# A change to a kernel

A Trainium2 kernel in raw Bass. Each change is traced through the code before it is run; then its result is given, and at the end why.

## The inputs

From the reference program:

~~~python
kernel_name = 'mk_xattn_ffn_d1_seqx_r8_0d5e2b'
~~~

The reference program's inputs, by name, type and shape:

~~~text
x: float32 [4, 256, 256]
ctx_512: float32 [4, 256, 64]
L0_xattn_W_k: float32 [64, 64]
L0_xattn_b_k: float32 [64]
L0_xattn_ln_gamma: float32 [256]
L0_xattn_ln_beta: float32 [256]
L0_ffn_router_w: float32 [32, 256]
L0_ffn_router_b: float32 [32]
L0_ffn_gate_w: float32 [32, 192, 256]
L0_ffn_up_w: float32 [32, 192, 256]
L0_ffn_down_w: float32 [32, 256, 192]
L0_ffn_shared_gate_w: float32 [192, 256]
L0_ffn_shared_up_w: float32 [192, 256]
L0_ffn_shared_down_w: float32 [256, 192]
~~~

## The kernel

This version passes the check below. Parts that the changes do not touch are left out, as marked.

~~~python
from contextlib import ExitStack
import concourse.bass as bass
from concourse import mybir
F32 = mybir.dt.float32
BF16 = mybir.dt.bfloat16
I32 = mybir.dt.int32
U32 = mybir.dt.uint32
ALU = mybir.AluOpType
ACT = mybir.ActivationFunctionType
AX = mybir.AxisListType
P = 128
B, S, H = 4, 256, 256
D = 64
NE, TOPK, I = 32, 4, 192
ROUTED_SCALE = 1.8
T = B * S
NT = T // P
TB = S // P
HALF = NT // 2
RSQRT_BITS = 0x5F3759DF
HC = H // P
GU = 2 * I
ROUTES = T * TOPK
PAIRS = NE // 2
PARTS = 4
PART_ROWS = P // PARTS
SPILL_PAIRS = 15
OFTEN = 2
LISTS_AFTER = 9
SPILL_SLOTS = 2 * SPILL_PAIRS * PARTS
TILES = NE + 2 * SPILL_PAIRS
# ... lines 32 to 38 stand in the diff
PACED = 20
PACED_GATES = (1, 1, 2, 2, 3, 3, 4, 5, 6, 6, 7)
FIRST = TOPK
ON_PE = (1, 5, 7)
ON_DVE = (0, 2, 3, 4, 6)
EARLY = 5
PIECES = ((0, 0, 4), (1, 0, 4), (2, 0, 4), (3, 0, 4), (4, 0, 4), (5, 0, 4), (6, 0, 2), (7, 0, 2), (6, 2, 4), (7, 2, 4))
LATE_TILES = NT - EARLY
ADDED = 2 * OFTEN
IDLE_END = 8
BEFORE_ROWS = 4
NEXT = 28
FUSED = GU + NE
SLOT_BITS, TOKEN_BITS = 18, 20
FIRST_ROUTE = 64 * NT * TOPK
ROWS_ON_ACT = (13, 14, 15, 29, 30, 31)
ROWS_ON_DVE = tuple(n for n in range(NT * TOPK) if n not in ROWS_ON_ACT)
EARLY_DOWNS = 4
I0, I1 = 128, 64
BOTH = 2 * I0
UP0 = I0 + 2 * I1
LN_EPS, SIM_EPS = 1e-5, 1e-6
SIM_SCALE = float(H) ** -0.5
def build(nc, x, xT, ctxT, wkT, bk, gamma, beta, w_sh, router_b, w_gu, w_da, w_db, out):
    es = ExitStack()
    with es:
        def sb(name, shape, dt=F32):
            return es.enter_context(nc.sbuf_tensor(name, shape, dt))
        def pb(name):
            return es.enter_context(nc.psum_tensor(name, [P, 512], F32))
        def sem(name):
            return es.enter_context(nc.semaphore(name))
# ... lines 71 to 76 left out
        wdb = sb("wdb", [P, PAIRS + 1, H])
        LAST = NE - 1
        W = HC * GU
        def space(room, first, end):
            at = [first]
            def take(parts, words, dt=F32):
                a = room[0:parts, at[0]:at[0] + words]
                at[0] += words
                assert at[0] <= end
# ... lines 86 to 89 left out
        ctxT_s = scratch(D + 1, T)
        wkT_s = scratch(D + 1, D)
        kvT = scratch(D, B * 2 * S).rearrange("p (b g s) -> p b g s", b=B, g=2)
        kv = scratch(P, NT * D)
        outT = scratch(D, T)
        gam = scratch(D, S)
        bet = scratch(P, S)
        stats = scratch(P, NT * 6).rearrange("p (k s) -> p k s", k=NT)
        ctx_sum = scratch(D + 1, B)
# ... lines 99 to 106 left out
        counts = held(P, (HALF - (EARLY - HALF) + 1) * NE)
        total = counts[:, (HALF - (EARLY - HALF)) * NE:]
# ... lines 109 to 166 left out
        rsum = sb("rsum", [P, NT])
        top = sb("top", [P, NT, 8])
        topi = sb("topi", [P, NT, 8], U32)
        w4 = sb("w4", [P, NT, TOPK])
        wsum = sb("wsum", [P, NT])
        factor = sb("factor", [P, NT * TOPK])
        idx = sb("idx", [P, TILES], I32)
        to = sb("to", [P, TILES], I32)
        slot_ei = sb("slot_ei", [P, 1], I32)
        spills = sb("spills", [P, 1], I32)
        awaited = sb("awaited", [P, 1], I32)
        token_row = sb("token_row", [P, LATE_TILES * P])
        added_token = sb("added_token", [P, ADDED])
        added_weight = sb("added_weight", [P, ADDED])
        too_early = sb("too_early", [P, 1])
        token_weight = weight_i[:, :].bitcast(F32)
        xg = [xn[:, u, :] for u in range(NT)] + [xnT_flat[:, u * H:(u + 1) * H] for u in range(RING - NT)]
        xgT = sb("xgT", [P, 2, HC, P])
        gate = sb("gate", [P, 4 * P])
        sg = gate[:, 0:2 * I].rearrange("p (n i) -> p n i", n=2)
        h = sb("h", [P, 4 * P])
        hT = sb("hT", [P, 4 * P])
        y = sb("y", [P, 4, H])
        act_T = [h, hT]
        landing = wgu[:, 16 * W:16 * W + NC * H].rearrange("p (k c h) -> p k c h", k=NT, c=TOPK)
        ps_x = [pb(f"ps_x{n}") for n in range(2)]
        ps_g = [pb(f"ps_g{n}") for n in range(2)]
        ps_h = [pb(f"ps_h{n}") for n in range(2)]
# ... lines 195 to 201 stand in the diff
        w_slot = [sem(f"w_slot{n}") for n in range(SLOTS)]
        dve_const, pool_const = sem("dve_const"), sem("pool_const")
        ctx_centred, kv_done, kv_copied, kvT_scaled = sem("ctx_centred"), sem("kv_done"), sem("kv_copied"), sem("kvT_scaled")
        oT_done, oT_copied = sem("oT_done"), sem("oT_copied")
        sim_done, sq_done, z_ready, exp_done = sem("sim_done"), sem("sq_done"), sem("z_ready"), sem("exp_done")
        sim_arg, sim_log, sim_guess, row_log, row_guess = (
            sem(n) for n in ("sim_arg", "sim_log", "sim_guess", "row_log", "row_guess"))
        xT_done, xT_copied = sem("xT_done"), sem("xT_copied")
        x2_added, dev_done, rs_ready, x2_ready = sem("x2_added"), sem("dev_done"), sem("rs_ready"), sem("x2_ready")
        logit_done, logit_copied = sem("logit_done"), sem("logit_copied")
        top_ready, wexp_done, rows_in = sem("top_ready"), sem("wexp_done"), sem("rows_in")
        oh_ready, rank_done, rank_read = sem("oh_ready"), sem("rank_done"), sem("rank_read")
        distance_ready, eqr_on_act, factor_ready = sem("distance_ready"), sem("eqr_on_act"), sem("factor_ready")
        values_ready, eqr_ready, idx_done, idx_read = (
            sem(n) for n in ("values_ready", "eqr_ready", "idx_done", "idx_read"))
        spill_values, spill_eqr, spill_idx_done, spill_idx_read, spill_idx_ready = (
# ... lines 218 to 225 stand in the diff
        r_xT, r_xTc, r_gu, r_silu, r_mul, r_hT, r_hTc, r_dn, r_y = (
            sem(n) for n in ("r_xT", "r_xTc", "r_gu", "r_silu", "r_mul", "r_hT", "r_hTc", "r_dn", "r_y"))
        m_gate, m_up, m_silu, m_act = (sem(n) for n in ("m_gate", "m_up", "m_silu", "m_act"))
        gathered = [sem(f"gathered{n}") for n in range(RING)]
        scattered = [sem(f"scattered{n}") for n in range(4)]
        w4_ready, scales_ready, y_summed, summed_out = (
            sem(n) for n in ("w4_ready", "scales_ready", "y_summed", "summed_out"))
        y_in, final, out_done = [sem(f"y_in{n}") for n in range(len(PIECES))], sem("final"), sem("out_done")
        def w_up(e, c):
            return wgu[:, (e * HC + c) * GU:(e * HC + c + 1) * GU]
        def w_up_all(e):
            return wgu[:, e * HC * GU:(e + 1) * HC * GU]
        def w_down0(e):
            return wda[:, e * H:(e + 1) * H]
        def w_down1(e):
            at = e % 2 * I1
            return wdb[at:at + I1, e // 2, :]
        def weight_matrix(k, c):
            at = ON_PE.index(k) * TOPK + c
            return wda[:, 16 * H + at * P:16 * H + (at + 1) * P]
        def added_rows(s):
            at = s % OFTEN * LATE_TILES * P
            if s < OFTEN:
                return wgu[:, 16 * W + NC * H + at:16 * W + NC * H + at + LATE_TILES * P]
            return wsh_flat[:, at:at + LATE_TILES * P]
        def sum_bank(k):
            return ps_x[0] if k == NT - 2 else (ps_h[0], ps_g[1], ps_g[0])[ON_PE.index(k)]
        def spill_slot(s):
# ... lines 254 to 256 left out
            return wdb[at:at + I1, s // 2 % 2 * PARTS + n, :]
        y_flat = y.rearrange("p a h -> p (a h)")
        xgT_flat = xgT.rearrange("p a c t -> p (a c t)")
        shared_h = ([y_flat[:, n * I:(n + 1) * I] for n in range(5)] + [xgT_flat[:, n * I:(n + 1) * I] for n in range(2)]
                    + [h[:, 0:I]])
        shared_hT0 = [hT[:, 2 * n * P:(2 * n + 1) * P] for n in range(2)]
        shared_hT1 = [hT[:, (2 * n + 1) * P:(2 * n + 2) * P] for n in range(2)]
        h_first = [h[:, 0:I0], h[:, I0:2 * I0]]
        h_rest = [h[:, 2 * I0:2 * I0 + I1], h[:, 2 * I0 + I1:2 * I]]
        hT_first = [hT[:, 0:P], hT[:, P:2 * P]]
        hT_rest = [hT[0:I1, 2 * P:3 * P], hT[I1:2 * I1, 2 * P:3 * P]]
        def sim_bank(k):
            return (ps_x, ps_g, ps_h, ps_y)[k // 2][k % 2]
        fused_bank = [ps_g[0], ps_g[1], ps_h[0], ps_h[1], ps_y[0], ps_y[1], ps_g[0], ps_g[1]]
        shared_sums = [bank[:, half * H:(half + 1) * H] for half in range(2) for bank in (ps_y[0], ps_y[1], ps_g[0], ps_g[1])]
        sum_order = (0, 4, 1, 5, 2, 6, 3, 7)
        def kvT_bank(b):
            return sim_bank(HALF + b)[0:D, 0:S]
        def kv_bank(b):
            return sim_bank(HALF + b)[:, S:S + TB * D]
        def oT_bank(b):
            return sim_bank(HALF + b)[0:D, 0:S]
        block = es.enter_context(nc.Block())
        @block.sync
        def _(sp):
            xv = x.rearrange("(k p) h -> p k h", p=P)
            sp.dma_start(ctxT_s[0:D, :], ctxT).then_inc(ctx_in, 16)
            sp.dma_start(wkT_s[0:D, :], wkT).then_inc(ctx_in, 16)
            sp.dma_start(wkT_s[D:D + 1, :], bk).then_inc(ctx_in, 16)
# ... lines 286 to 294 stand in the diff
            by_pair = w_db[:, 0:NE * H].rearrange("i (m t h) -> i m t h", t=2, h=H)
            def load_group(g):
                a, b, done = g * GROUP, (g + 1) * GROUP, w_group[g]
                sp.dma_start(wgu[:, a * HC * GU:b * HC * GU], w_gu[:, a * HC * GU:b * HC * GU]).then_inc(done, 16)
                sp.dma_start(wda[:, a * H:b * H], w_da[:, a * H:b * H]).then_inc(done, 16)
                for t in range(2):
                    sp.dma_start(wdb[t * I1:(t + 1) * I1, a // 2:b // 2, :], by_pair[:, a // 2:b // 2, t, :]).then_inc(done, 16)
            sp.dma_start(w_down0(SHARED), w_da[:, SHARED * H:(SHARED + 1) * H]).then_inc(w_shared, 16)
            sp.dma_start(w_down1(SHARED), w_db[:, SHARED * H:(SHARED + 1) * H]).then_inc(w_shared, 16)
            for g in range(BEFORE_ROWS):
                load_group(g)
            rv = rows_d[1:T + 1, :].rearrange("(p k) h -> p k h", p=P)
            sp.dma_start(rows_d[0:1, :], x[0:1, :]).then_inc(rows_in, 16)
            for n in range(2):
                sp.wait_ge(x2_ready, 4 * n + 4)
                sp.dma_start(rv[:, 4 * n:4 * n + 4, :], xn[:, 4 * n:4 * n + 4, :]).then_inc(rows_in, 16)
            for g in range(BEFORE_ROWS, PACED // GROUP):
                load_group(g)
            def load_late(e):
                done = w_pair[(e - PACED) // 2]
                sp.dma_start(w_up_all(e), w_gu[:, e * HC * GU:(e + 1) * HC * GU]).then_inc(done, 16)
                sp.dma_start(w_down0(e), w_da[:, e * H:(e + 1) * H]).then_inc(done, 16)
                sp.dma_start(w_down1(e), w_db[:, e * H:(e + 1) * H]).then_inc(done, 16)
            sp.wait_ge(gathered[1], 16)
            yv = y_d[0:ROUTES, :].rearrange("(p k c) h -> p k c h", p=P, c=TOPK)
            for k in range(EARLY, NT):
                sp.dma_start(yv[:, k, :, :], wide[:, :].bitcast(F32).unsqueeze(1).to_broadcast([P, TOPK, H])).then_inc(zeroed, 16)
            sp.wait_ge(w4_ready, 1)
            sp.dma_start(w_d[0:ROUTES, :].rearrange("(p n) o -> p (n o)", p=P), w4.rearrange("p k c -> p (k c)")).then_inc(w_table, 16)
            sp.dma_start(w_d[ROUTES:ROUTES + TILES * P, :].rearrange("(t p) o -> t (p o)", p=P),
                         wide[0:TILES, 0:2 * P].bitcast(F32)).then_inc(w_table, 16)
# ... lines 326 to 344 left out
            def spill_loads(first, end):
                for q in range(first, end):
# ... lines 347 to 351 left out
            sp.wait_ge(spill_idx_ready, 1)
            load_late(LAST)
            spill_loads(1, OFTEN)
            with sp.If(n_pairs > OFTEN):
                spill_loads(OFTEN, SPILL_PAIRS)
            n_awaited = nc.sync.value_load(awaited[0:1, 0:1], min_val=0, max_val=SPILL_PAIRS)
            for u in range(4):
                sp.wait_ge(scattered[u], ((n_awaited * 2 + (2 * PAIRS + 3 - u)) >> 2) * 16)
            for n, (k, c, d) in enumerate(PIECES):
                sp.dma_start(landing[:, k, c:d, :], yv[:, k, c:d, :]).then_inc(y_in[n], 16)
            for u in range(RING):
                sp.wait_ge(gathered[u], (2 * (PAIRS + OFTEN) + RING - 1 - u) // RING * 16)
            ov = out.rearrange("(k p) h -> p k h", p=P)
            for q in range(4):
                last = 2 * q + 1
                sp.wait_ge(final, sum(k <= last for k in ON_DVE))
                sp.wait_ge(summed_out, sum(k <= last for k in ON_PE))
                sp.dma_start(ov[:, 2 * q:2 * q + 2, :], xres[:, 2 * q:2 * q + 2, :]).then_inc(out_done, 16)
            sp.wait_ge(out_done, 64)
        @block.gpsimd
        def _(pool):
            g = nc.gpsimd
            g.memset(ident[:, :], 0.0).then_inc(pool_step, 1)
            g.memset(lower[:, :], 1.0).then_inc(pool_step, 1)
            g.memset(ones[:, :], 1.0)
            pool.wait_ge(pool_step, 2)
            g.affine_select(out=ident[:, :], in_=ident[:, :], compare_op=ALU.not_equal, fill=1.0,
                            base=0, pattern=[[-1, P]], channel_multiplier=1)
            g.affine_select(out=lower[:, :], in_=lower[:, :], compare_op=ALU.is_gt, fill=0.0,
                            base=0, pattern=[[1, P]], channel_multiplier=-1)
            g.iota(iota_f[:, :], pattern=[[1, P]], base=0, channel_multiplier=0, allow_small_or_imprecise_dtypes=True)
            g.iota(iota_b[:, :], pattern=[[1, P]], base=0, channel_multiplier=0, allow_small_or_imprecise_dtypes=True)
            g.iota(pcol[:, :], pattern=[[0, 1]], base=0, channel_multiplier=1, allow_small_or_imprecise_dtypes=True)
            g.iota(dummy[:, :], pattern=[[P, TILES]], base=ROUTES + FIRST_ROUTE, channel_multiplier=1, allow_small_or_imprecise_dtypes=True)
            g.iota(token_row[:, :], pattern=[[1, LATE_TILES], [NT, P]], base=1 + EARLY, channel_multiplier=0, allow_small_or_imprecise_dtypes=True)
            g.iota(weight_i[:, :], pattern=[[0, 1]], base=64 << 23, channel_multiplier=1 << 23)
            g.memset(wide[:, :], 0.0).then_inc(pool_const, 1)
            pool.wait_ge(pool_const, 1)
            g.tensor_scalar(factor[:, :], iota_f[:, 0:NC], 1.0 / NC, 1.0, ALU.mult, ALU.add).then_inc(factor_ready, 1)
# ... lines 391 to 397 stand in the diff
                    pool.wait_ge(r_xT, j - RING + 1)
                g.indirect_dma_start(xg[j % RING], None, rows_d, bass.IndirectOffsetOnAxis(ap=idx[:, j:j + 1], axis=0)).then_inc(
                    gathered[j % RING], 16)
            def scatter(j):
                pool.wait_ge(r_y, j + 1)
                g.indirect_dma_start(y_d, bass.IndirectOffsetOnAxis(ap=to[:, j:j + 1], axis=0), y[:, j % 4, :], None).then_inc(
# ... lines 404 to 410 stand in the diff
            def scatters(m):
                scatter(2 * m)
                scatter(2 * m + 1)
            pool.wait_ge(rows_in, 16 * 3)
            pool.wait_ge(idx_ready, 1)
            for j in range(2 * LEAD):
                gather(j)
            pool.wait_ge(to_ready, 1)
            pool.wait_ge(zeroed, 16 * LATE_TILES)
            for m in range(PAIRS):
                scatters(m)
                if m + LEAD < PAIRS:
# ... lines 423 to 438 stand in the diff
                for q in range(first, end):
                    with pool.If(n_pairs > q):
                        if q >= OFTEN:
                            gathers(PAIRS + q)
                        scatters(PAIRS + q)
            spill_pairs(0, OFTEN)
            with pool.If(n_pairs > OFTEN):
                spill_pairs(OFTEN, SPILL_PAIRS)
        @block.scalar
        def _(act):
            a = nc.scalar
            a.preload_act_table_set("natural_log_exp_and_others")
            def copy_kv(b):
                act.wait_ge(kv_done, b + 1)
                a.activation(kvT[:, b, 0, :], kvT_bank(b), ACT.Copy, scale=1.0 / S).then_inc(kv_copied, 1)
                a.activation(kv[:, b * TB * D:(b + 1) * TB * D], kv_bank(b), ACT.Copy, scale=1.0 / S).then_inc(kv_copied, 1)
            def copy_outT(b):
                act.wait_ge(oT_done, b + 1)
                a.activation(outT[:, b * S:(b + 1) * S], oT_bank(b), ACT.Copy).then_inc(oT_copied, 1)
            def square(k):
                act.wait_ge(sim_done, k + 1)
                a.activation(z2[:, k, :], sim_bank(k)[:, 0:S], ACT.Square, accum_out=sq_sum[:, 0, k:k + 1]).then_inc(sq_done, 1)
            def guess_sim(n):
                cols = slice(n * HALF, (n + 1) * HALF)
                act.wait_ge(sim_arg, n + 1)
                a.activation(logs[:, 0, cols], arg[:, 0, cols], ACT.Ln).then_inc(sim_log, 1)
                act.wait_ge(sim_log, n + 1)
                a.activation(rs_s[:, cols], logs[:, 0, cols], ACT.Exp, scale=-0.5).then_inc(sim_guess, 1)
# ... lines 467 to 473 left out
            def guess_row(n):
                cols = slice(n * HALF, (n + 1) * HALF)
                act.wait_ge(dev_done, (n + 1) * HALF)
# ... lines 477 to 483 left out
            def normalise(k):
                if k % HALF == 0:
                    act.wait_ge(rs_ready, k // HALF + 1)
# ... lines 487 to 498 left out
            def distances(first, end):
                act.wait_ge(rank_read, first // (NC // 2) + 1)
                for n in range(first, end):
                    i = ROWS_ON_ACT.index(n)
                    a.activation(distance[i % 6], iota_f[:, :], ACT.Square, scale=-1.0, bias=place[:, n:n + 1]).then_inc(distance_ready, 1)
            def row_hot(first, end):
                for n in range(first, end):
# ... lines 506 to 595 left out
            def spill_silu(s):
# ... lines 597 to 599 left out
                else:
                    act.wait_ge(m_act, PAIRS)
# ... lines 602 to 622 left out
            for m in range(PAIRS):
# ... lines 624 to 645 left out
            with act.If(n_pairs > OFTEN):
                for q in range(OFTEN, SPILL_PAIRS):
# ... lines 648 to 653 left out
        def _(pe):
            t = nc.tensor
            def project(b):
                pe.wait_ge(ctx_centred, b + 1)
                t.matmul(kvT_bank(b), wkT_s, ctxT_s[:, b * S:(b + 1) * S], start=True, stop=True)
                for c in range(TB):
                    k = b * TB + c
                    last = t.matmul(kv_bank(b)[:, c * D:(c + 1) * D], ctxT_s[:, k * P:(k + 1) * P], wkT_s, start=True, stop=True)
                last.then_inc(kv_done, 1)
            def attend(b):
# ... lines 664 to 666 left out
                for c in range(TB):
                    k = TB * b + c
                    last = t.matmul(oT_bank(b), kv[:, k * D:(k + 1) * D], xnT[:, c, b * S:(b + 1) * S],
                                    start=(c == 0), stop=(c == TB - 1))
                last.then_inc(oT_done, 1)
            def similarity(b):
                pe.wait_ge(oT_copied, b + 1)
                pe.wait_ge(kvT_scaled, b + 1)
                for k in range(TB * b, TB * b + TB):
                    t.matmul(sim_bank(k)[:, :], outT[:, k * P:(k + 1) * P], kvT[:, b, :, :].rearrange("p g s -> p (g s)"),
                             start=True, stop=True).then_inc(sim_done, 1)
            def transpose_x(k):
                pe.wait_ge(x2_added, k + 1)
                if k >= 2:
                    pe.wait_ge(xT_copied, k - 1)
                for c in range(HC):
                    last = t.transpose(ps_x[k % 2][:, c * P:(c + 1) * P], xres[:, k, c * P:(c + 1) * P], ident[:, :])
                last.then_inc(xT_done, 1)
            def fused_up(k):
                pe.wait_ge(xT_copied, k + 1)
                if k == 0:
                    pe.wait_ge(w_fused, 16)
                pe.wait_ge(z_ready, min(k + 3, NT))
                if k >= 6:
                    pe.wait_ge(s_mul, k - 5)
                for c in range(HC):
                    last = t.matmul(fused_bank[k][:, 0:FUSED], xnT[:, c, k * P:(k + 1) * P], wsh[:, c, :],
                                    start=(c == 0), stop=(c == HC - 1))
                last.then_inc(s_gu, 1)
            def warm(count):
# ... lines 697 to 703 stand in the diff
            attend(0)
            project(2)
            attend(1)
            similarity(0)
            similarity(1)
            project(3)
            attend(2)
            attend(3)
            similarity(2)
            similarity(3)
            def shared_transpose(s):
                pe.wait_ge(s_mul, max(s + 1, 4))
                if s >= 2:
                    pe.wait_ge(s_hTc, s - 1)
                t.transpose(ps_h[s % 2][:, 0:P], shared_h[s][:, 0:I0], ident[:, :])
                t.transpose(ps_h[s % 2][0:I1, P:2 * P], shared_h[s][:, I0:I], ident[:, :]).then_inc(s_hT, 1)
            def shared_down(s):
                pe.wait_ge(s_hTc, s + 1)
                if s == 0:
                    pe.wait_ge(w_shared, 32)
                if s < 4:
                    pe.wait_ge(s_mul, s + 5)
                t.matmul(shared_sums[s], shared_hT0[s % 2], w_down0(SHARED), start=True, stop=False)
                t.matmul(shared_sums[s], shared_hT1[s % 2], wdb[:, PAIRS, :], start=False, stop=True).then_inc(s_dn, 1)
            ranks = [ps_x[n][:, 0:HALF * NE].rearrange("p (k e) -> p k e", k=HALF) for n in range(2)]
            totals = ps_x[1][:, HALF * NE:(HALF + 1) * NE]
            def rank_half(n):
                own = oh4[:, n * HALF:(n + 1) * HALF, :, :]
                for c in range(TOPK):
                    t.matmul(ranks[n], lower[:, :], own[:, :, c, :], start=(n == 0 and c == 0), stop=False)
                for d in range(1, HALF):
                    for c in range(TOPK):
                        last = t.matmul(ranks[n][:, d:HALF, :], ones[:, :], own[:, 0:HALF - d, c, :], start=False, stop=(d == HALF - 1 and c == TOPK - 1))
# ... lines 737 to 741 left out
            def rank_carry():
                pe.wait_ge(xT_copied, NT)
                for k in range(HALF):
                    for c in range(TOPK):
                        t.matmul(ranks[1], ones[:, :], oh4[:, k:k + 1, c, :].to_broadcast([P, HALF, NE]), start=(k == 0 and c == 0), stop=False)
# ... lines 747 to 830 left out
            def spill_up(s):
# ... lines 832 to 836 left out
                else:
                    pe.wait_ge(m_act, PAIRS - 1 + s)
# ... lines 839 to 894 left out
            for m in range(PAIRS):
# ... lines 896 to 910 left out
            down(PAIRS - 1)
# ... lines 912 to 947 left out
            def last_sums():
# ... lines 949 to 951 left out
                pe.wait_ge(added_ready, 1)
# ... lines 953 to 958 left out
                t.matmul(sum_bank(NT - 2)[:, 0:H], ones[:, :], wide[:, 0:H], start=False, stop=True).then_inc(added_done, 1)
                for k in ON_PE:
                    sum_routes(k)
            with pe.If(n_pairs < OFTEN + 1):
                last_sums()
            with pe.If(n_pairs > OFTEN):
                for q in range(OFTEN, SPILL_PAIRS):
# ... lines 966 to 969 left out
        def _(dve):
# ... lines 971 to 980 left out
            v.memset(wdb[I1:2 * I1, PAIRS, :], 0.0)
            link(v.memset(ctxT_s[D:D + 1, :], 1.0))
# ... lines 983 to 988 left out
            def sum_ctx(b):
                keep(("sum", b), v.tensor_reduce(ctx_sum[:, b:b + 1], ctxT_s[:, b * S:(b + 1) * S], AX.X, ALU.add, negate=True))
            def centre_ctx(b):
                after(("sum", b))
                v.tensor_scalar(ctxT_s[:, b * S:(b + 1) * S], ctxT_s[:, b * S:(b + 1) * S], float(S), ctx_sum[:, b:b + 1],
                                ALU.mult, ALU.add).then_inc(ctx_centred, 1)
            def columns(n):
                return slice(n * HALF, (n + 1) * HALF)
            def moments(n):
                dve.wait_ge(x_in[n], 16)
                for k in range(n * HALF, (n + 1) * HALF):
                    keep(("stats", k), v.bn_stats(stats[:, k, :], xres[:, k, :]))
                for k in range(n * HALF, (n + 1) * HALF):
                    after(("stats", k))
                    keep(("mv", k), v.bn_aggr(mv[:, k, :], stats[:, k, :]))
                after(("mv", n * HALF + HALF - 1))
                keep(("eps", n), v.tensor_scalar(eps_x[:, columns(n)], mv[:, columns(n), 1:2].rearrange("p k o -> p (k o)"),
                                                 SIM_EPS * H, SIM_EPS * H * LN_EPS, ALU.mult, ALU.add))
                keep(("less_mean", n), v.tensor_scalar(less_mean[:, columns(n)], mv[:, columns(n), 0:1].rearrange("p k o -> p (k o)"),
                                                       -1.0, -1.0 / S, ALU.mult, ALU.add))
            def sim_argument(n):
                dve.wait_ge(sq_done, (HALF, HALF + 2)[n])
                after(("eps", n))
                if n == 1:
                    after(("sim_var", 5))
                    v.tensor_tensor(arg[:, 0, 4:6], sim_mv[:, :, 1:2].rearrange("p k o -> p (k o)"), eps_x[:, 4:6], ALU.add)
                    v.scalar_tensor_tensor(arg[:, 0, 6:8], sq_sum[:, 0, 6:8], 1.0 / S, eps_x[:, 6:8], ALU.mult, ALU.add).then_inc(sim_arg, 1)
                    return
                v.scalar_tensor_tensor(arg[:, 0, columns(n)], sq_sum[:, 0, columns(n)], 1.0 / S, eps_x[:, columns(n)],
                                       ALU.mult, ALU.add).then_inc(sim_arg, 1)
            def sim_variances():
                for k in (4, 5):
                    dve.wait_ge(sim_done, k + 1)
                    keep(("sim_stats", k), v.bn_stats(stats[:, k, :], sim_bank(k)[:, 0:S]))
# ... lines 1023 to 1033 left out
            def scores(k):
                keep(("z", k), v.scalar_tensor_tensor(z2[:, k, :], sim_bank(k)[:, S:2 * S], rs_s[:, k:k + 1], bet, ALU.mult, ALU.add))
# ... lines 1036 to 1038 left out
            def inverse_sums(n):
                dve.wait_ge(exp_done, (n + 1) * HALF)
# ... lines 1041 to 1044 left out
            def row_rsqrt(n):
                dve.wait_ge(dev_done, (n + 1) * HALF)
# ... lines 1047 to 1050 left out
            def centre(k):
                after(("less_mean", k // HALF))
                keep(("centred", k), v.tensor_scalar(xres[:, k, :], xres[:, k, :], less_mean[:, k:k + 1], None, ALU.add))
            def evict_logits(k):
                dve.wait_ge(s_gu, k + 1)
                if k == 0:
                    dve.wait_ge(router_in, 16)
                if k % HALF == 0:
                    dve.wait_ge(rs_ready, k // HALF + 1)
                v.scalar_tensor_tensor(logits[:, k, :], fused_bank[k][:, GU:FUSED], rs[:, k:k + 1], rt_b[:, :],
                                       ALU.mult, ALU.add).then_inc(logit_copied, 1)
            def top_values(k):
                dve.wait_ge(logit_copied, k + 1)
                keep(("top", k), v.max(top[:, k, :], logits[:, k, :]))
            def top_experts(k):
                after(("top", k))
                keep(("topi", k), v.max_index(topi[:, k, :], top[:, k, :], logits[:, k, :]))
            def one_hot(n):
                after(("topi", (n + 1) * HALF - 1))
                v.tensor_tensor(oh4[:, columns(n), :, :], iota_f[:, 0:NE].unsqueeze(1).unsqueeze(1).to_broadcast([P, HALF, TOPK, NE]),
                                topi[:, columns(n), 0:TOPK].unsqueeze(3).to_broadcast([P, HALF, TOPK, NE]), ALU.is_equal).then_inc(oh_ready, 1)
            def shared_product(s):
                dve.wait_ge(s_silu, s + 1)
                v.scalar_tensor_tensor(shared_h[s], fused_bank[s][:, I:GU], rs[:, s:s + 1], sg[:, s % 2, :],
                                       ALU.mult, ALU.mult).then_inc(s_mul, 1)
            def shared_sum(s):
                dve.wait_ge(s_dn, s % HALF + HALF + 1)
                dve.wait_ge(x2_ready, s + 1)
                v.scalar_tensor_tensor(xres[:, s, :], shared_sums[s], less_mean[:, s:s + 1], xres[:, s, :],
                                       ALU.subtract, ALU.add).then_inc(s_sum, 1)
            dve.wait_ge(ctx_in, 48)
            sum_ctx(0)
            sum_ctx(1)
            centre_ctx(0)
            sum_ctx(2)
            centre_ctx(1)
            sum_ctx(3)
            centre_ctx(2)
            centre_ctx(3)
# ... lines 1090 to 1099 stand in the diff
            scores(1)
            highest(0)
            scores(2)
            highest(1)
# ... lines 1104 to 1109 stand in the diff
            add_attention(1)
            sim_argument(1)
            add_attention(2)
            add_attention(3)
            sim_rsqrt(1)
            scores(4)
            scores(5)
            highest(4)
            scores(6)
            highest(5)
            scores(7)
            highest(6)
            highest(7)
            row_rsqrt(0)
            evict_logits(0)
            evict_logits(1)
            inverse_sums(1)
            for k in range(HALF, NT):
                add_attention(k)
            def half(n):
                return slice(n * NC // 2, (n + 1) * NC // 2)
            def values(n):
                v.tensor_scalar(lists3[:, half(n), :], oh3[:, half(n), :], token_weight, None, ALU.mult).then_inc(values_ready, 1)
            def after_one_hot(n):
                dve.wait_ge(oh_ready, n + 1)
                values(n)
            def place_products(n):
                dve.wait_ge(rank_done, n + 1)
                ranks = ps_x[n][:, 0:HALF * NE].rearrange("p (k e) -> p k e", k=HALF)
                keep(("prod", n), v.tensor_tensor(prod4[:, columns(n), :, :], oh4[:, columns(n), :, :],
                                                  ranks.unsqueeze(2).to_broadcast([P, HALF, TOPK, NE]), ALU.mult))
                if n == 1:
                    keep("total", v.tensor_copy(counts[:, :], ps_x[1][:, (EARLY - HALF) * NE:(HALF + 1) * NE]))
# ... lines 1143 to 1148 left out
            def row_hot(first, end):
                if end > NC // 2:
                    dve.wait_ge(s_gu, NT)
                for n in range(first, end):
# ... lines 1153 to 1211 left out
            link(v.tensor_tensor(w4[:, :, :], top[:, :, 0:TOPK], top[:, :, 0:1].to_broadcast([P, NT, TOPK]), ALU.subtract))
# ... lines 1213 to 1215 left out
            for made in act_T:
                v.memset(made[I1:2 * I1, BOTH:BOTH + P], 0.0)
                zeroed = v.memset(made[0:I1, BOTH + P:2 * BOTH], 0.0)
            link(zeroed)
            dve.wait_ge(wexp_done, 1)
            link(v.tensor_reduce(wsum[:, :], w4[:, :, :], AX.X, ALU.add))
            link(v.reciprocal(wsum[:, :], wsum[:, :]))
            link(v.scalar_tensor_tensor(w4[:, :, :], w4[:, :, :], ROUTED_SCALE,
                                        wsum[:, :].unsqueeze(2).to_broadcast([P, NT, TOPK]), ALU.mult, ALU.mult))
            dve.sem_inc(w4_ready, 1)
            def spill_starts():
                link(v.memset(pre[:, :, :], 0.0))
                link(v.tensor_scalar(over_i[:, :], total[:, :], float(PART_ROWS - 1 - P), None, ALU.add))
                link(v.tensor_scalar(over_i[:, :], over_i[:, :], 5, None, ALU.arith_shift_right))
                link(v.tensor_scalar(over_f[:, :], over_i[:, :], 0.0, None, ALU.max))
                link(v.tensor_copy(pre[:, 0, 16:], over_f[:, :]))
            def spill_starts_summed():
                for n in range(5):
                    a, b = n % 2, 1 - n % 2
                    link(v.tensor_tensor(pre[:, b, 16:], pre[:, a, 16:], pre[:, a, 16 - (1 << n):16 + NE - (1 << n)], ALU.add))
                link(v.tensor_tensor(base[:, :], incl, over_f[:, :], ALU.subtract))
                link(v.tensor_scalar(base[:, :], base[:, :], float(PART_ROWS), None, ALU.mult))
            def spill_experts():
                link(v.tensor_scalar(passed[:, :], incl, pcol[:, :], None, ALU.is_le))
                link(v.tensor_reduce(slot_e[:, :], passed[:, :], AX.X, ALU.add))
                link(v.tensor_scalar(slot_ei[:, :], slot_e[:, :], float(NE - 1), None, ALU.min))
                link(v.tensor_scalar(spills[:, :], pre[:, 1, 15 + NE:16 + NE], float(2 * PARTS - 1), None, ALU.add))
                link(v.tensor_scalar(spills[:, :], spills[:, :], 3, None, ALU.arith_shift_right))
                link(v.tensor_reduce(too_early[:, :], counts[:, 0:NE], AX.X, ALU.max))
                link(v.tensor_scalar(passed[:, 0:1], spills[:, :], float(OFTEN), None, ALU.is_gt))
# ... lines 1246 to 1252 stand in the diff
            def added_one_hots_ready(made):
                link(made)
                with dve.If(n_awaited > 0):
                    for s in range(ADDED):
                        v.memset(added_rows(s), 0.0)
                v.memset(added_token[:, :], 0.0).then_inc(added_ready, 1)
            def starts_by_expert():
                link(v.tensor_tensor(spill_prod3, oh3, base[:, :].unsqueeze(1).to_broadcast([P, NC, NE]), ALU.mult))
            def starts():
                link(v.tensor_reduce(start_of[:, :], spill_prod3, AX.X, ALU.add))
                link(v.scalar_tensor_tensor(start_of[:, :], place[:, :], float(1 - P), start_of[:, :], ALU.add, ALU.add))
            def spill_places():
                link(v.scalar_tensor_tensor(start_of[:, :], place[:, :], float(P), start_of[:, :], ALU.is_ge, ALU.mult))
                link(v.tensor_scalar(place_i[:, 0, :], start_of[:, :], -1.0, None, ALU.add))
                v.tensor_scalar(place_i[:, 1, :], place_i[:, 0, :], P - 1, None, ALU.bitwise_and)
                link(v.tensor_scalar(place_i[:, 2, :], place_i[:, 0, :], 7, None, ALU.arith_shift_right))
                link(v.tensor_copy(place_f[:, :, :], place_i[:, 1:3, :]))
            def spill_tiles():
                link(v.tensor_tensor(eqj3, iota_b[:, 0:NE].unsqueeze(1).to_broadcast([P, NC, NE]),
                                     place_f[:, 1, :].unsqueeze(2).to_broadcast([P, NC, NE]), ALU.is_equal))
            def spill_tokens():
                v.tensor_scalar(spill_list3, eqj3, token_weight, None, ALU.mult).then_inc(spill_values, 1)
            def spill_rows(first, end):
                for n in range(first, end):
                    last = v.tensor_scalar(spill_eqr3[:, n, :], iota_b[:, :], place_f[:, 0, n:n + 1], 1.0 + n / NC, ALU.is_equal, ALU.mult)
                if end == NC:
                    last.then_inc(spill_eqr, 1)
            def spill_lists():
# ... lines 1281 to 1284 left out
                dve.sem_inc(spill_idx_ready, 1)
# ... lines 1286 to 1312 left out
            def spill_pair(q):
                spill_product(2 * q)
                spill_product(2 * q + 1)
                evictions(PAIRS + q)
# ... lines 1317 to 1345 left out
            for m in range(8, PAIRS):
# ... lines 1347 to 1350 left out
                if m == PAIRS - 2:
                    link(v.tensor_copy(added_token[:, :], idx[:, NE:NE + ADDED]))
                    added_one_hot(0, OFTEN)
            with dve.If(n_pairs > 0):
                spill_product(0)
            evictions(PAIRS - 1)
# ... lines 1357 to 1361 left out
            with dve.If(n_pairs > 0):
                evictions(PAIRS)
            added_one_hots_ready(added_one_hot(OFTEN, ADDED))
            with dve.If(n_pairs > 1):
                evictions(PAIRS + 1)
            def add_route(k, c):
                so_far = xres[:, k, :]
                if k == NT - 2 and c == 0:
                    dve.wait_ge(added_done, 1)
                    so_far = sum_bank(k)[:, 0:H]
                return v.scalar_tensor_tensor(xres[:, k, :], landing[:, k, c, :], w4[:, k, c:c + 1], so_far, ALU.mult, ALU.add)
            def add_routes(k):
                for n, (tile, first, end) in enumerate(PIECES):
                    if tile == k:
                        dve.wait_ge(y_in[n], 16)
                        for c in range(first, end):
# ... lines 1378 to 1385 left out
            with dve.If(n_pairs < OFTEN + 1):
                last_tiles()
            with dve.If(n_pairs > OFTEN):
                for q in range(OFTEN, SPILL_PAIRS):
# ... lines 1390 to 1393 left out
def kernel(x, ctx_512, L0_xattn_W_k, L0_xattn_b_k, L0_xattn_ln_gamma, L0_xattn_ln_beta, L0_ffn_router_w,
# ... lines 1395 to 1404 left out
    arrays = {
        "x": np.asarray(x).reshape(T, H),
        "xT": np.asarray(x).reshape(T, HC, P).transpose(2, 1, 0),
        "ctxT": np.asarray(ctx_512).transpose(2, 0, 1).reshape(D, T),
        "wkT": np.asarray(L0_xattn_W_k).T,
        "bk": np.asarray(L0_xattn_b_k).reshape(1, D),
        "gamma": np.asarray(L0_xattn_ln_gamma).reshape(1, S),
        "beta": np.asarray(L0_xattn_ln_beta).reshape(1, S),
# ... lines 1413 to 1424 left out
    return r.results[0]["out"].reshape(B, S, H)
~~~

## The check

Each version is built for the chip and then run in the instruction-level simulator with its race detector on. The run must end, and the outputs must be finite and agree with the reference within bounds. A version can fail by a data race, a semaphore race, a deadlock, NaN or inf, wrong values, a read of memory that it has not written, or a refusal by the build. The simulator fills memory that was never written with NaN and refuses most reads of bytes that still belong to an earlier tile. The race detector takes semaphore waits and drains, with what follows from them, as order. Queue order serves between TensorE's matmuls and transposes, except in the row-tile case below; on another engine it does not order a compute instruction's write after an earlier compute instruction's read, whatever the distance. It also counts as data races, when nothing orders them, two engines on one PSUM bank and 32-partition quadrant, reads included; two matmuls from different row tiles of one tiling mode into one bank and quadrant; and two Pool instructions in which different Q7 cores both read or both write the same 16 partitions, the cores being counted from each operand's start partition. A wait on an engine's compute instruction covers its earlier compute instructions. Most reads of SBUF or PSUM bytes last written under another tensor's name are refused, padding included.

## Change 1, to the kernel above

~~~diff
--- before.py
+++ after.py
@@ -32,7 +32,7 @@
 SLOTS = 4
 RING = 16
 LEAD = 6
-SPILL_LEAD = 4
+SPILL_LEAD = 6
 GROUP = 4
 SHARED = NE
 LATE = 24
@@ -195,7 +195,7 @@
         ps_y = [pb(f"ps_y{n}") for n in range(2)]
         x_in = [sem(f"x_in{n}") for n in range(2)]
         xT_in = [sem(f"xT_in{n}") for n in range(2)]
-        ctx_in, affine_in, router_in, w_fused = sem("ctx_in"), sem("affine_in"), sem("router_in"), sem("w_fused")
+        ctx_in, gamma_in, beta_in, router_in, w_fused = sem("ctx_in"), sem("gamma_in"), sem("beta_in"), sem("router_in"), sem("w_fused")
         w_shared = sem("w_shared")
         w_group = [sem(f"w_group{n}") for n in range(PACED // GROUP)]
         w_pair = [sem(f"w_pair{n}") for n in range((NE - PACED) // 2)]
@@ -218,8 +218,9 @@
             sem(n) for n in ("spill_values", "spill_eqr", "spill_idx_done", "spill_idx_read",
                              "spill_idx_ready"))
         idx_ready, to_ready, spill_ready = sem("idx_ready"), sem("to_ready"), sem("spill_ready")
-        w_table, zeroed, added_in, added_ready, added_done = (
-            sem(n) for n in ("w_table", "zeroed", "added_in", "added_ready", "added_done"))
+        w_table, zeroed, added_ready, added_done = (
+            sem(n) for n in ("w_table", "zeroed", "added_ready", "added_done"))
+        added_in = [sem(f"added_in{n}") for n in range(2)]
         dve_step, pool_step = sem("dve_step"), sem("pool_step")
         s_gu, s_silu, s_mul, s_hT, s_hTc, s_dn, s_sum = (
             sem(n) for n in ("s_gu", "s_silu", "s_mul", "s_hT", "s_hTc", "s_dn", "s_sum"))
@@ -286,9 +287,9 @@
             for n in range(2):
                 sp.dma_start(xnT[:, :, n * 512:(n + 1) * 512], xT[:, :, n * 512:(n + 1) * 512]).then_inc(xT_in[n], 16)
                 if n == 0:
-                    sp.dma_start(gam, gamma.to_broadcast([D, S])).then_inc(affine_in, 16)
+                    sp.dma_start(gam, gamma.to_broadcast([D, S])).then_inc(gamma_in, 16)
                     sp.dma_start(xres[:, 0:4, :], xv[:, 0:4, :]).then_inc(x_in[0], 16)
-                    sp.dma_start(bet, beta.to_broadcast([P, S])).then_inc(affine_in, 16)
+                    sp.dma_start(bet, beta.to_broadcast([P, S])).then_inc(beta_in, 16)
             sp.dma_start(xres[:, 4:8, :], xv[:, 4:8, :]).then_inc(x_in[1], 16)
             sp.dma_start(wsh[:, :, :], w_sh).then_inc(w_fused, 16)
             sp.dma_start(rt_b[:, :], router_b.to_broadcast([P, NE])).then_inc(router_in, 16)
@@ -391,7 +392,7 @@
             for b in range(B):
                 pool.wait_ge(kv_copied, 2 * b + 1)
                 if b == 0:
-                    pool.wait_ge(affine_in, 32)
+                    pool.wait_ge(gamma_in, 16)
                 g.tensor_tensor(kvT[:, b, 1, :], kvT[:, b, 0, :], gam, ALU.mult).then_inc(kvT_scaled, 1)
             def gather(j):
                 if j >= RING:
@@ -404,7 +405,7 @@
                     scattered[j % 4], 16)
             def gather_weight(s):
                 g.indirect_dma_start(added_weight[:, s:s + 1], None, w_d, bass.IndirectOffsetOnAxis(ap=to[:, NE + s:NE + s + 1], axis=0)).then_inc(
-                    added_in, 16)
+                    added_in[s // OFTEN], 16)
             def gathers(m):
                 gather(2 * m)
                 gather(2 * m + 1)
@@ -423,16 +424,14 @@
                     gathers(m + LEAD)
                 if m == PAIRS - SPILL_LEAD:
                     pool.wait_ge(spill_idx_ready, 1)
-                if PAIRS <= m + SPILL_LEAD < PAIRS + OFTEN:
-                    gathers(m + SPILL_LEAD)
-                if m == PAIRS - 5:
-                    pool.wait_ge(spill_idx_ready, 1)
                     pool.wait_ge(w_table, 32)
-                    gather_weight(0)
-                    gather_weight(1)
-                if m == PAIRS - 2:
-                    gather_weight(2)
-                    gather_weight(3)
+                if m >= PAIRS - SPILL_LEAD and m < PAIRS - SPILL_LEAD + 2 * OFTEN:
+                    n = m - (PAIRS - SPILL_LEAD)
+                    if n % 2 == 0:
+                        gathers(PAIRS + n // 2)
+                    else:
+                        gather_weight(n - 1)
+                        gather_weight(n)
             pool.wait_ge(spill_ready, 1)
             n_pairs = g.value_load(awaited[0:1, 0:1], min_val=0, max_val=SPILL_PAIRS)
             def spill_pairs(first, end):
@@ -697,7 +696,7 @@
                 for _ in range(count):
                     t.matmul(sim_bank(0)[:, :], ones[:, :], wide[:, :], start=True, stop=True)
             pe.wait_ge(pool_const, 1)
-            warm(16)
+            warm(6)
             pe.wait_ge(ctx_in, 48)
             project(0)
             project(1)
@@ -1090,10 +1089,7 @@
             moments(0)
             for k in range(HALF):
                 centre(k)
-            moments(1)
-            for k in range(HALF, NT):
-                centre(k)
-            dve.wait_ge(affine_in, 32)
+            dve.wait_ge(beta_in, 16)
             sim_argument(0)
             sim_rsqrt(0)
             scores(0)
@@ -1104,6 +1100,9 @@
             scores(3)
             highest(2)
             highest(3)
+            moments(1)
+            for k in range(HALF, NT):
+                centre(k)
             sim_variances()
             inverse_sums(0)
             add_attention(0)
@@ -1246,7 +1245,7 @@
                 link(v.scalar_tensor_tensor(too_early[:, :], too_early[:, :], float(P), passed[:, 0:1], ALU.is_gt, ALU.max))
                 v.scalar_tensor_tensor(awaited[:, :], spills[:, :], 0.0, too_early[:, :], ALU.add, ALU.mult).then_inc(spill_ready, 1)
             def added_one_hot(first, end):
-                dve.wait_ge(added_in, 16 * end)
+                dve.wait_ge(added_in[first // OFTEN], 16 * OFTEN)
                 for s in range(first, end):
                     made = v.tensor_scalar(added_rows(s), token_row[:, :], added_token[:, s:s + 1], added_weight[:, s:s + 1], ALU.is_equal, ALU.mult)
                 return made
~~~

### Trace

1. Hunks in order.
   - `SPILL_LEAD` goes 4 → 6.
   - Semaphore `affine_in` becomes `gamma_in` and `beta_in`.
   - `added_in` becomes a list of two.
   - The SP loads of `gam` and `bet` increment the new semaphores.
   - Pool waits `gamma_in` 16 before scaling `kvT`.
   - `gather_weight(s)` increments `added_in[s // OFTEN]`.
   - The Pool pair loop reschedules the spill row gathers (`xg`, `idx`, `gathered`) and the weight gathers (`added_weight`, `to`, `w_d`).
   - `warm(16)` becomes `warm(6)`, on bank `ps_x[0]`.
   - DVE waits `beta_in` 16, and `moments(1)` with `centre(4..7)` moves behind `highest(3)` (`stats`, `mv`, `eps_x`, `less_mean`, `xres`).
   - `added_one_hot` waits on one of the two `added_in`.

2. `gam` and `bet`. The old semaphore received two increments of 16, and both readers waited for 32. Each new one receives one DMA's 16 and is waited for at 16. The Trainium skill's DMA page says that only the full 16 of a DMA means its data has landed, and warns that two DMAs sharing a semaphore can fill each other's count; neither new semaphore is shared. Pool reads only `gam`: `g.tensor_tensor(kvT[:, b, 1, :], kvT[:, b, 0, :], gam, ALU.mult)`. On DVE, `scores` reads `bet`, and no printed DVE line reads `gam`. Both readers are covered.

3. Does dropping DVE's wait on `gam` lose order for a later overwrite of that scratch? Pool observes the DMA at b = 0 and reads `gam` for b = 0..3, incrementing `kvT_scaled` each time. `similarity(b)` waits `kvT_scaled, b + 1` and increments `sim_done`, and ACT's `square` carries that to `sq_done`. DVE work after tile 7's similarity is behind all four reads and the load. The scratch overlay is partly left out, but the chain replaces the direct wait. For `bet`, Pool's lost direct wait could matter to a Pool overwrite or to work that learned of the load through Pool; no printed Pool write goes there, and DVE still waits for the load.

4. `moments(1)`: reads before writes. It waits `x_in[1], 16`; that DMA is issued by SP before any SP wait, so no cycle forms. `sim_argument(0)` needs `("eps", 0)`, kept in `moments(0)`, and writes `arg[:, 0, 0:4]`. `scores(0..3)` read `rs_s` columns 0..3 and banks of tiles 0..3. None of these takes columns 4..7 of `eps_x`, `less_mean` or `xres`. The first printed uses of the second half are `sim_argument(1)` with `eps_x[:, 4:6]` and `add_attention(4..7)`, all later. The keys `("eps", 1)` and `("less_mean", 1)` are therefore kept before `after` asks for them.

5. Now `moments(1)`, followed by the `centre` calls, sits directly before `sim_variances`, which writes `stats[:, 4, :]` and `stats[:, 5, :]` again. Queue order on DVE does not order a write after an earlier read. Are the `bn_aggr` reads of stats 4 and 5 finished? Inside `moments(1)`, `after(("mv", n * HALF + HALF - 1))` waits on the aggregate of tile 7, and a wait on an engine's compute instruction covers its earlier compute instructions, so the aggregates of 4, 5 and 6 are covered too. This stands before the `eps` instruction and hence before `sim_variances`. Closed. `stats` 6 and 7 are now live later than before, but no later than `sim_variances`' own use of the same buffer.

6. `centre(4)` writes `xres[:, 4, :]` in place after `after(("less_mean", 1))`. That instruction comes after all `bn_stats` reads of `xres`, so the write after read is ordered. PE and ACT reach `xres` rows through `x2_added`, which follows `add_attention(k)`. The body of `add_attention` is left out; it ran after `centre` before and still does, now with `sim_variances`, `inverse_sums(0)`, tiles 0..3 and the second similarity stage between.

7. Could the later position stall ACT or PE in a cycle? DVE's block here waits only on a load and on its own steps. ACT and PE may be delayed, and none of their progress is needed by the block. Closed.

8. `warm(6)`. Each warm matmul writes all of `ps_x[0]` with start=True. `similarity(0)` later writes the same whole bank with start=True, on the same queue. Nothing counts the warm matmuls. Only timing changes.

9. Pool schedule, with PAIRS = 16 and `LEAD` = 6. m = 0..9 calls `gathers(6..15)`.
   - m = 10: `scatters(10)`, then waits for `spill_idx_ready` 1 and `w_table` 32. n = 0, so `gathers(16)`, j = 32, 33.
   - m = 11: n = 1, `gather_weight(0)` and `gather_weight(1)`.
   - m = 12: n = 2, `gathers(17)`, j = 34, 35.
   - m = 13: n = 3, `gather_weight(2)` and `gather_weight(3)`.
   - m = 14, 15: nothing more.

   All four row gathers and four weight gathers occur once. The final SP count for u = 0 is (36 + 15)//16·16 = 48, meeting j = 0, 16, 32. For u = 4 it is 47//16 = 2, so 32, meeting j = 4 and 20.

10. Ring reuse. `gather(32)` waits `r_xT` 17, which says tile 16 has left `xg[0]`; j = 33 waits 18, j = 34 waits 19, j = 35 waits 20. These are tiles of pairs 8 and 9. Pool has passed `scatter(21)` by m = 10, so they are in the past. The earlier issue cannot overwrite an unread slot. Increments of `gathered[0]` by j = 16 and j = 32 stay apart: the transpose of 16 follows its gather and precedes j = 32.

11. Sources. `gathers(16)` reads `idx[:, 32:34]`, and `gather_weight` reads `to[:, 32..35]` and `w_d`. The old code guarded these by `spill_idx_ready` and `w_table, 32`; both waits now stand at m = 10, ahead of every such instruction. `w_table` gets exactly two DMAs of 16.

12. Can the earlier wait at m = 10 deadlock? While Pool waits, scatters 0..21 are issued. `y` has four slots, so DVE can complete evictions of pairs 11 and 12, whose slots pairs 9 and 10 used; pair 13 needs pair 11's scatters. A cycle needs `dve.sem_inc(spill_idx_ready, 1)` to come after DVE's eviction of pair 13. The call of `spill_lists` is left out. The old code blocked at m = 11, freeing DVE through pair 13, so the change tightens the bound by one pair. `LISTS_AFTER = 9` is printed, suggesting a place near pair 9, but its use is not printed. No printed line shows a cycle. SP's own `spill_idx_ready` wait precedes `load_late(LAST)`, which pair 15 needs; that is unchanged.

13. The other wait, `w_table`, at m = 10: SP issues it after `w4_ready`, `gathered[1]` and the zeroing DMAs. DVE increments `w4_ready` in the list preparation, ahead of the `range(8, PAIRS)` loop. Lines 326 to 344 of SP come after it, so they cannot hold it back. Closed.

14. `added_in`. `gather_weight(0)` and `(1)` give `added_in[0]` 32; 2 and 3 give `added_in[1]` 32. `added_one_hot(0, 2)` waits index 0//2 = 0 for 16·2 = 32; `added_one_hot(2, 4)` waits index 1 for 32. Under the old shared counter, the wait for 32 could have been met partly by gathers 2 and 3 once they move closer; the split removes that race. Both calls wait on gathers now at m = 11 and m = 13, and gather 2 and 3 no longer wait for pair 14.

15. Destinations of the one-hots. `added_rows(0..1)` lies past `landing` in `wgu`: start 16·768 + 8192 words, length 768, reaching into expert 27's weights. The DVE call stays at m = 14, and its `added_in[0]` gathers are at m = 11 as before, so no order was bought by the moved gathers. `added_rows(2..3)` lies in `wsh_flat`; its call also keeps its place.

16. Weighing. Two semaphores more bring the printed total to about 135, below the 256 on the core, of which some are reserved. The riskiest new access is `sim_variances` rewriting `stats` soon after `moments(1)`, closed by `after(("mv", n * HALF + HALF - 1))`. The remaining doubt is the unprinted position of the `spill_idx_ready` increment against pair 13's eviction. The forecast is a pass.

Verdict before the run: it passes the check (chance of passing: 87 in 100).

### Result

The version passed the check. It also gave the right result on a Trainium2 chip.

## Why change 1 passed

A near version failed with a semaphore race:

~~~text
SemaphoreRace: Pool (I-3012) increments semaphore 172:added_in from 32 to 48 and is not ordered after DVE (I-6506)'s wait for it >= 32, which can be met by Pool (I-2982) (incremented it to 16), Pool (I-2985) (incremented it to 32) and also by Pool (I-2985) (incremented it to 32) and this update: on hardware the wait may pass after either.
~~~

From that version to this one (the hunks that bear on the fault; 6 others are left out):

~~~diff
--- before.py
+++ after.py
@@ -219,6 +219,7 @@
                              "spill_idx_ready"))
         idx_ready, to_ready, spill_ready = sem("idx_ready"), sem("to_ready"), sem("spill_ready")
-        w_table, zeroed, added_in, added_ready, added_done = (
-            sem(n) for n in ("w_table", "zeroed", "added_in", "added_ready", "added_done"))
+        w_table, zeroed, added_ready, added_done = (
+            sem(n) for n in ("w_table", "zeroed", "added_ready", "added_done"))
+        added_in = [sem(f"added_in{n}") for n in range(2)]
         dve_step, pool_step = sem("dve_step"), sem("pool_step")
         s_gu, s_silu, s_mul, s_hT, s_hTc, s_dn, s_sum = (
@@ -405,5 +406,5 @@
             def gather_weight(s):
                 g.indirect_dma_start(added_weight[:, s:s + 1], None, w_d, bass.IndirectOffsetOnAxis(ap=to[:, NE + s:NE + s + 1], axis=0)).then_inc(
-                    added_in, 16)
+                    added_in[s // OFTEN], 16)
             def gathers(m):
                 gather(2 * m)
@@ -1245,5 +1246,5 @@
                 v.scalar_tensor_tensor(awaited[:, :], spills[:, :], 0.0, too_early[:, :], ALU.add, ALU.mult).then_inc(spill_ready, 1)
             def added_one_hot(first, end):
-                dve.wait_ge(added_in, 16 * end)
+                dve.wait_ge(added_in[first // OFTEN], 16 * OFTEN)
                 for s in range(first, end):
                     made = v.tensor_scalar(added_rows(s), token_row[:, :], added_token[:, s:s + 1], added_weight[:, s:s + 1], ALU.is_equal, ALU.mult)
~~~

The place most easily broken is the weight-gather count. `SPILL_LEAD = 6` puts `gather_weight(2)` and `gather_weight(3)` at m = 13. They follow `scatters(13)`, which needs only `r_y` 28, whereas they used to follow `scatters(14)`, which needs `r_y` 30.

DVE's first `added_one_hot(0, OFTEN)` runs at m = 14. Most likely the old `r_y` 30 came from an eviction after that wait, which kept the third increment behind it. The eviction lines of that loop are left out.

The near version has one `added_in` and, most likely, the same Pool schedule, since no hunk shown touches that loop (6 are left out). Its message names I-3012 raising it from 32 to 48, unordered after DVE's wait for >= 32; I-3012 is likely `gather_weight(2)`. The skill's DMA page gives the danger: with DMAs in flight sharing a semaphore, engine completions of a later one can fill the count before an earlier one has fully landed, so `added_weight` could be read stale.

Here `added_in[s // OFTEN]` and `dve.wait_ge(added_in[first // OFTEN], 16 * OFTEN)` give each pair of gathers its own semaphore. Each receives exactly 32 and is waited for at 32, so no third gather can meet the wait.

The moved `moments(1)` is kept right by `after(("mv", n * HALF + HALF - 1))` ahead of `sim_variances`.

The trace in hindsight. The forecast was right. Step 14 decided it: it gives the race of the shared counter and the split that removes it, which the near version's message confirms. Recounted: SP's final wait on `gathered[0]` is for 48, each `added_in` ends at 32, and the printed semaphores come to 135. Step 12 left open whether `spill_idx_ready` is raised before DVE needs pair 11's scatters; its lines are left out and `LISTS_AFTER` was only a hint. The completed run settles that no deadlock occurs there. Steps 3 and 6 also leaned on left-out lines, the scratch overlay and the body of `add_attention`; the pass shows no race reported in either.

To carry over. When DMAs that share a counting semaphore are issued earlier, check that each increment beyond a wait's threshold is still ordered after that wait or after the increments that the wait counts; if it is ordered after neither, the groups awaited separately need separate semaphores.
